# A change to a kernel

A Trainium2 kernel in raw Bass. Each change is traced through the code before it is run; then its result is given, and at the end why.

## The inputs

From the reference program:

~~~python
kernel_name = 'mk_prb_d1_jaxref_r4_42e5b3'
~~~

The reference program's inputs, by name, type and shape:

~~~text
L0_attn_x: float32 [8, 512, 256]
L0_attn_in_proj_w: float32 [512, 256]
L0_attn_in_proj_b: float32 [512]
L0_attn_conv_w: float32 [256, 1, 4]
L0_attn_conv_b: float32 [256]
L0_attn_bc_w: float32 [32, 256]
L0_attn_bc_b: float32 [32]
L0_attn_dt_w: float32 [256, 256]
L0_attn_dt_b: float32 [256]
L0_attn_A_log: float32 [256, 16]
L0_attn_D: float32 [256]
L0_attn_out_w: float32 [256, 256]
L0_attn_out_b: float32 [256]
L0_attn_ln_g: float32 [256]
L0_attn_ln_b: float32 [256]
L0_ffn_rw1: float32 [256, 256]
L0_ffn_rb1: float32 [256]
L0_ffn_rw2: float32 [256, 8]
L0_ffn_rb2: float32 [8]
L0_ffn_we1: float32 [8, 256, 1024]
L0_ffn_be1: float32 [8, 1024]
L0_ffn_we2: float32 [8, 1024, 256]
L0_ffn_be2: float32 [8, 256]
~~~

## The kernel

This version passes the check below. Parts that the changes do not touch are left out, as marked.

~~~python
from contextlib import ExitStack
import concourse.bass as bass
from concourse import mybir
from concourse.alu_op_type import AluOpType as ALU
ACT = mybir.ActivationFunctionType
AX = mybir.AxisListType
F32 = mybir.dt.float32
BF16 = mybir.dt.bfloat16
I32 = mybir.dt.int32
P = 128
B, L, D = 8, 512, 256
KD = D // P
NST, TAPS = 16, 4
E, H, TOPK = 8, 1024, 2
KH = H // P
TOK = B * L
TT = TOK // P
TB = L // P
EPS = 1e-5
MT = TOPK * TOK // P + E - 1
STEPS = 9
assert STEPS * B - 1 == MT
MC = MT + 3
PARTS = 96
BW = H + D
C_INB, C_CW, C_CB, C_DTB, C_D, C_AL, C_RB1, C_BCB, NCOL = 0, 4, 12, 14, 16, 18, 50, 52, 53
W_IN, W_BC, W_DT, W_OUT, NW = 0, 512, 608, 864, 1120
K_ID, K_IOTA, K_J, K_128, K_RST, K_TOK, K_PAD, NK = 0, 128, 256, 256 + MC, 288 + MC, 544 + MC, 576 + MC, 577 + MC
def held(eng, value):
    return value if isinstance(value, int) else eng.to_reg(value)
def build(nc, x, cols, rows, wmix, wroute, brows, we1, we2, consts, constb, out):
    ctx = ExitStack()
    with ctx:
        def sb(name, shape, dt=F32):
            return ctx.enter_context(nc.sbuf_tensor(name, shape, dt))
        def sem(name):
            return ctx.enter_context(nc.semaphore(name))
        psum = {n: ctx.enter_context(nc.psum_tensor("ps_" + n, [P, 512], F32))
                for n in ("up0", "up1", "tr0", "tr1", "yx", "bb", "bc", "fr")}
        xn_d = nc.dram_tensor("xn_scratch", [TOK, D], F32, kind="Internal").ap()
        xnt_d = nc.dram_tensor("xnt_scratch", [B * P, KD * L], F32, kind="Internal").ap()
# ... lines 42 to 70 left out
        sp = sb("sp", [P, KD, L])
# ... lines 72 to 81 left out
        RSQ = 12
# ... lines 83 to 98 left out
        def flat(a):
            return a.rearrange("p k l -> p (k l)")
# ... lines 101 to 106 left out
        ti1 = head[:, 10 * TT:11 * TT].bitcast(I32)
        rowb = flat(sp[:, :, :])[:, 384:384 + D + E]
        ks = flat(u[:, :, :])[:, 0:NK - P]
        tri = flat(u[:, :, :])[:, NK - P:NK - P + P // 2].bitcast(BF16)
        ones = flat(u[:, :, :])[:, NK - P // 2:NK].bitcast(BF16)
        spare = w2.rearrange("p e k d -> p (e k d)")[0:PARTS, (E - 1) * KH * D:(E - 1) * KH * D + BW]
        stage0, stage1 = spare[:, 0:H], spare[:, H:BW]
        xtb = [xnt, xc]
        rv = [gs, dtt]
        rt = y
        wr = th[:, 0:KD * 264].rearrange("p (k n) -> p k n", k=KD)
        logit = xtok[:, 0, :].rearrange("p (t e) -> p t e", e=E)
        x_v = x.rearrange("(b j p) d -> b p j d", p=P, j=TB)
        xn_v = xn_d.rearrange("(b j p) d -> b p j d", p=P, j=TB)
        out_v = out.rearrange("(b j p) d -> b p j d", p=P, j=TB)
        xnt_v = xnt_d.rearrange("(b p) (k l) -> b p k l", p=P, k=KD)
        s_l2 = sem("s_l2")
        nslot_big = xtok[:, :, :].rearrange("p j f -> p (j f)")[:, 0:E * MC]
        XP = 4
        s_x = [sem(f"s_x{q}") for q in range(XP)]
# ... lines 127 to 129 left out
        s_xn = sem("s_xn")
        s_res = sem("s_res")
        s_xnw = [sem(f"s_xnw{q}") for q in range(2)]
        s_acc = sem("s_acc")
        s_xtw = [sem(f"s_xtw{q}") for q in range(2)]
        s_wm = sem("s_wm")
        s_k2 = sem("s_k2")
        s_brow = sem("s_brow")
        s_pb = sem("s_pb")
        s_brd = sem("s_brd")
        s_tr = sem("s_tr")
# ... lines 141 to 146 left out
        s_lg2 = sem("s_lg2")
        s_const2 = sem("s_const2")
        s_scaled = sem("s_scaled")
        with nc.Block() as block:
# ... lines 151 to 157 left out
                def store(h, q):
                    sync.wait_ge(s_xn, h * 8 + 4 * q + 4)
                    sync.dma_start(xn_v[h * 2 + q], xnb[q]).then_inc(s_xnw[q], 16)
                    sync.wait_ge(s_xt, h * 4 + 2 * q + 2)
                    sync.dma_start(xnt_v[h * 2 + q], xtb[q]).then_inc(s_xtw[q], 16)
                with sync.Fori(0, B // 2) as i:
                    for q in range(2):
                        store(i, q)
                for q in range(2):
                    sync.wait_ge(s_xnw[q], 16 * B // 2)
                    sync.wait_ge(s_xtw[q], 16 * B // 2)
            @block.gpsimd
            def _(pool):
                for r in range(3):
                    pool.dma_start(spare[32 * r:32 * r + 32, :], brows).then_inc(s_brow, 16)
                with pool.Fori(0, B // 2) as i:
                    for q in range(2):
                        n = i * 2 + q
                        xa = xall[:, bass.ts(n, TB), :]
                        normed, summed = held(pool, n * 4 + 4), held(pool, n * 2 + 1)
                        pool.wait_ge(s_const2, 48)
                        pool.wait_ge(s_xn, normed)
                        pool.tensor_tensor(xa, xa, xnb[q], ALU.add).then_inc(s_res, 1)
                        pool.wait_ge(s_const2, 48)
                        pool.wait_ge(s_res, summed)
                        pool.tensor_tensor(xa, xa, rowb[:, 0:D].unsqueeze(1).to_broadcast([P, TB, D]),
                                           ALU.add).then_inc(s_res, 1)
                        pool.wait_ge(s_res, n * 2 + 2)
                        pool.dma_start(out_v[n], xa).then_inc(s_acc, 16)
                pool.wait_ge(s_acc, 16 * B)
            @block.vector
            def _(dve):
                def tokens(first, last, c):
                    n = TT // XP
                    for piece in range(first, last):
                        dve.wait_ge(s_x[piece], 16)
                        for t in range(piece * n, piece * n + n):
                            dve.bn_stats(stat1[:, t, :], xall[:, t, :]).then_inc(s_st, 1)
                        dve.wait_ge(s_st, piece * n + n)
                        for t in range(piece * n, piece * n + n):
                            dve.bn_aggr(mv1[:, t, :], stat1[:, t, :]).then_inc(s_ag, 1)
                    dve.wait_ge(s_ag, last * n)
                    at = slice(first * n, last * n)
                    rsqrt(dve, rstd1[:, at], mv1[:, at, 1], ti1[:, at], tf1[:, at], s_rs, c)
                def norm(h, q):
                    if h > 0:
                        dve.wait_ge(s_xnw[q], h * 16)
                        dve.wait_ge(s_tr, (h * 2 + q) * 2 - 2)
                        dve.wait_ge(s_res, (h * 2 + q) * 2 - 2)
                    for j in range(TB):
                        t = (h * 2 + q) * TB + j
                        dve.tensor_scalar(xnb[q][:, j, :], xall[:, t, :], mv1[:, t, 0:1], rstd1[:, t:t + 1], ALU.subtract, ALU.mult).then_inc(s_xn, 1)
                def hidden(h, q):
                    for m in range(KD):
                        dve.wait_ge(s_rt, h * 4 + 2 * q + m + 1)
                        dve.scalar_tensor_tensor(rv[q][:, m, :], rt[:, m, :], 1.0, rv[q][:, m, :],
                                                 ALU.add, ALU.mult).then_inc(s_rs2, 1)
                tokens(0, 1, 0)
                norm(0, 0)
                norm(0, 1)
                tokens(1, 2, RSQ)
                dve.wait_ge(s_const, 48)
                dve.tensor_scalar(wr[:, :, 256:264], wr[:, :, 256:264], 0.5, None, ALU.mult).then_inc(s_scaled, 1)
                dve.tensor_scalar(dhalf[:, :], col[:, C_D:C_D + KD], 0.5, None, ALU.mult).then_inc(s_scaled, 1)
# ... lines 222 to 233 left out
            def _(pe):
                def turn(h, q):
                    pe.wait_ge(s_xn, h * 8 + 4 * q + 4)
                    pe.wait_ge(s_xt, h * 4 + 2 * q)
                    for k in range(KD):
                        ps = psum[f"up{k}"]
                        for j in range(TB):
                            mm = pe.transpose(ps[:, j * P:(j + 1) * P], xnb[q][:, j, k * P:(k + 1) * P], ident[:, :])
                        mm.then_inc(s_tr, 1)
                def route(h, q):
                    pe.wait_ge(s_xt, h * 4 + 2 * q + 2)
                    pe.wait_ge(s_rv, h * 4 + 2 * q)
                    for m in range(KD):
                        for k in range(KD):
                            mm = pe.matmul(psum[f"tr{m}"][:, :], wr[:, k, m * P:(m + 1) * P], xtb[q][:, k, :],
                                           start=(k == 0), stop=(k == KD - 1))
                        mm.then_inc(s_rm, 1)
                def logits(h, q):
                    pe.wait_ge(s_rs2, h * 4 + 2 * q + 2)
                    pe.wait_ge(s_lg, h * 2 + q)
                    for j in range(TB):
                        for k in range(KD):
                            mm = pe.matmul(psum["yx"][:, j * E:(j + 1) * E], rv[q][:, k, j * P:(j + 1) * P],
                                           wr[:, k, 256:264], start=(k == 0), stop=(k == KD - 1))
                    mm.then_inc(s_lg2, 1)
# ... lines 259 to 274 left out
            def _(act):
                act.dma_start(ident[:, :], consts[:, K_ID:K_ID + P]).then_inc(s_const, 16)
                act.dma_start(wr, wroute).then_inc(s_const, 16)
                act.dma_start(col[:, :], cols).then_inc(s_const, 16)
                act.dma_start(gam[:, :], rows[0:D].partition_broadcast(P)).then_inc(s_const2, 16)
                act.dma_start(rowb, rows[D:2 * D + E].partition_broadcast(P)).then_inc(s_const2, 16)
                act.dma_start(sel[:, :], constb[0:PARTS, 2 * P:2 * P + 32]).then_inc(s_const2, 16)
                act.dma_start(wm[:, :, :], wmix).then_inc(s_wm, 16)
                act.dma_start(ks, consts[:, P:NK]).then_inc(s_k2, 16)
                act.dma_start(flat(u[:, :, :])[:, NK - P:NK].bitcast(BF16), constb[:, 0:2 * P]).then_inc(s_k2, 16)
                def copy_xt(h, q):
                    act.wait_ge(s_xtw[q], h * 16)
                    for k in range(KD):
                        act.wait_ge(s_tr, h * 4 + 2 * q + k + 1)
                        act.activation(xtb[q][:, k, :], psum[f"up{k}"][:, :], ACT.Copy).then_inc(s_xt, 1)
                def hidden(h, q):
                    act.wait_ge(s_rs2, h * 4 + 2 * q)
                    for m in range(KD):
                        act.wait_ge(s_rm, h * 4 + 2 * q + m + 1)
                        act.activation(rv[q][:, m, :], psum[f"tr{m}"][:, :], ACT.Identity,
                                       bias=col[:, C_RB1 + m:C_RB1 + m + 1]).then_inc(s_rv, 1)
                        act.wait_ge(s_rv, h * 4 + 2 * q + m + 1)
                        act.activation(rt[:, m, :], rv[q][:, m, :], ACT.Tanh, scale=0.5).then_inc(s_rt, 1)
                def copy_logits(h, q):
                    act.wait_ge(s_lg2, h * 2 + q + 1)
                    act.activation(logit[:, bass.ts(h * 2 + q, TB), :],
                                   psum["yx"][:, 0:TB * E].rearrange("p (j e) -> p j e", e=E),
                                   ACT.Copy).then_inc(s_lg, 1)
                act.wait_ge(s_const, 48)
# ... lines 304 to 324 left out
        KT = TOPK * TT
        pv = th[:, 256:1024].rearrange("p (n c) -> p n c", c=KT)
        slotf, af, bf, idv, wv, l01, e2 = (pv[:, i, :] for i in range(7))
        sloti, ai, bi = (pv[:, i, :].bitcast(I32) for i in range(7, 10))
        em = pv[:, 10, :]
        cnt, nt, sinc, st = em[:, 0:8], em[:, 8:16], em[:, 16:24], em[:, 24:32]
        st128, unit = em[:, 32:40], em[:, 40:48]
        CH = 8
        NCH = KT // CH
        ob = [ring[:, q, :, :].rearrange("p k (a c) -> p (k a) c", c=P) for q in range(2)]
        pair = [a.rearrange("p b k l -> p (b k l)") for a in (da[:, :, :, :], gd[:, :, :, :])]
        oa = [a[:, 2 * CH * MC:3 * CH * MC].rearrange("p (a c) -> p a c", c=MC) for a in pair]
        ov = [a[:, 0:2 * CH * MC].rearrange("p (a v c) -> p a v c", v=2, c=MC) for a in pair]
        s_dch = sem("s_dch")
        s_l = sem("s_l")
        s_e2 = sem("s_e2")
        s_both = sem("s_both")
        s_cum = sem("s_cum")
        s_val = sem("s_val")
        s_ob = sem("s_ob")
        s_obh = sem("s_obh")
        s_oa = sem("s_oa")
        s_ov = sem("s_ov")
        s_idm = sem("s_idm")
        s_tab = sem("s_tab")
        s_sum = sem("s_sum")
        s_dafree = sem("s_dafree")
        s_an = sem("s_an")
        s_an0 = sem("s_an0")
        s_xnt = sem("s_xnt")
        s_xtok = sem("s_xtok")
        s_frdy = sem("s_frdy")
        s_ffree = sem("s_ffree")
        s_gt = sem("s_gt")
        s_gs = sem("s_gs")
        s_tap0 = sem("s_tap0")
# ... lines 361 to 365 left out
        s_bcf = sem("s_bcf")
# ... lines 367 to 398 left out
        CT = KD * (TAPS - 1)
        IN = 8
        NU = NST // IN
# ... lines 402 to 405 left out
        FS = 8
        F_OUT_LAST = F_OUT - 5
        def positive(n):
            return not isinstance(n, int) or n > 0
        with nc.Block() as block:
            @block.sync
            def _(sync):
                def load_xnt(b):
                    sync.wait_ge(s_frdy, b * FS - FS + F_G1 + 1)
                    sync.dma_start(xnt, xnt_v[b]).then_inc(s_xnt, 16)
                def load_xtok(b):
                    sync.wait_ge(s_acc, (b + B) * 16)
                    sync.dma_start(xtok[:, :, :], xn_v[b]).then_inc(s_xtok, 16)
# ... lines 419 to 432 left out
            def _(pool):
                def gather(j):
                    if positive(j):
                        pool.wait_ge(s_xg, j * 16)
                    pool.tensor_copy(gcur[:, :], gid[:, bass.ds(j, 1)]).then_inc(s_gc, 1)
                    this, last = held(pool, j + 1), held(pool, j)
                    pool.wait_ge(s_tab, 2)
                    pool.wait_ge(s_gc, this)
                    if positive(j):
                        pool.wait_ge(s_xtr, last)
                    pool.indirect_dma_start(xg[:, :], None, xn_d[:, :],
                                            bass.IndirectOffsetOnAxis(ap=gcur[:, :], axis=0)).then_inc(s_xg, 16)
                def scatter(s, b, i):
                    if positive(s):
                        pool.wait_ge(s_sct, s * 16)
                    if i == 4:
                        pool.wait_ge(s_acc, (b + B) * 16)
                    pool.tensor_copy(scur[:, :], sid[:, bass.ds(s, 1)]).then_inc(s_sc, 1)
                    this = held(pool, s + 1)
                    pool.wait_ge(s_tab, 2)
                    pool.wait_ge(s_sc, this)
                    pool.wait_ge(s_y, this)
                    pool.indirect_dma_start(out[:, :], bass.IndirectOffsetOnAxis(ap=scur[:, :], axis=0), yo[:, :], None,
                                            bounds_check=TOK - 1, oob_is_err=False,
                                            compute_op=ALU.add).then_inc(s_sct, 16)
                def add_state(b, i, r):
                    g = b * NST + i * NU + r
                    if i == 0 and r == 0:
                        pool.wait_ge(s_y0, (b + 1) * KD)
                    if positive(g):
                        pool.wait_ge(s_sum, g)
                    pool.wait_ge(s_hc, g + 1)
                    pool.tensor_tensor(y[:, :, :], y[:, :, :], ring[:, r, :, :], ALU.add).then_inc(s_sum, 1)
                def finish(b, tiles):
                    pool.wait_ge(s_zn, (b + 1) * TB)
                    pool.tensor_tensor(xtok[:, :, :], xtok[:, :, :],
                                       gam[:, :].unsqueeze(1).to_broadcast([P, TB, D]), ALU.mult).then_inc(s_zg, 1)
                    pool.wait_ge(s_sct, tiles * 16)
                    pool.wait_ge(s_zg, b + 1)
                    pool.dma_start(out_v[b], xtok[:, :, :], accum_op=ALU.add).then_inc(s_acc, 16)
                def step(b, i, prev=None, last=False):
                    s = b * STEPS + i
                    if i < IN:
                        add_state(b, i, 0)
                    if not (last and i >= STEPS - 4):
                        gather(s + 3)
                    if not (last and i == STEPS - 1):
                        scatter(s, b, i)
                    if i < IN:
                        add_state(b, i, 1)
                    if i == 3 and prev is not None:
                        finish(prev, s + 1)
                pool.wait_ge(s_brow, 48)
                n = [0]
                def link(ins):
                    n[0] += 1
                    ins.then_inc(s_pb, 1)
                    pool.wait_ge(s_pb, n[0])
                for part, (st_, lo, hi) in enumerate(((stage0, 0, H), (stage1, H, BW))):
                    bp = bpart[:, lo:hi]
                    link(pool.tensor_copy(bp, st_))
                    link(pool.tensor_tensor(st_, st_, bp, ALU.subtract))
                    link(pool.tensor_copy(bp[32:64, :], st_[32:64, :]))
                    link(pool.tensor_copy(bp[64:96, :], st_[64:96, :]))
                    pool.tensor_tensor(bp[64:96, :], st_[64:96, :], bp[64:96, :], ALU.subtract).then_inc(s_brd, 1)
                    pool.wait_ge(s_brd, part + 1)
                def weights_in(i, q, first=False):
                    placed, rows_in = held(pool, i * 2 + q - 1), held(pool, i * 2 + q + 1)
                    pool.wait_ge(s_val, 1)
                    if not first:
                        pool.wait_ge(s_idm, placed)
                    pool.wait_ge(s_oa, rows_in)
                    pool.tensor_tensor(ov[q][:, :, 1, :], oa[q],
                                       wv[:, bass.ts(i * 2 + q, CH)].unsqueeze(2).to_broadcast([P, CH, MC]),
                                       ALU.mult).then_inc(s_ov, 1)
                weights_in(0, 0, True)
                weights_in(0, 1, True)
                with pool.Fori(1, NCH // 2) as i:
                    weights_in(i, 0)
                    weights_in(i, 1)
                pool.wait_ge(s_acc, 16 * B)
                pool.wait_ge(s_tab, 2)
                for j in range(3):
                    gather(j)
                for i in range(4):
                    step(0, i)
                with pool.Fori(0, B - 1) as b:
                    for i in range(4, STEPS):
# ... lines 521 to 530 left out
            def _(act):
# ... lines 532 to 546 left out
                def gate_in(b, m, f):
                    if positive(b) and m == 0:
                        act.wait_ge(s_yg, b)
                    act.wait_ge(s_frdy, f + 1)
                    act.activation(gs[:, m, :], psum["fr"][:, :], ACT.Identity,
                                   bias=col[:, C_INB + KD + m:C_INB + KD + m + 1]).then_inc(s_ffree, 1)
                    act.wait_ge(s_dtt, b + 1)
                    act.wait_ge(s_ffree, f + 1)
                    act.activation(sp[:, m, :], gs[:, m, :], ACT.Tanh, scale=0.5).then_inc(s_gt, 1)
                def conv_tanh(b):
                    for m in range(KD):
                        act.wait_ge(s_tap, (b + 1) * CT)
                        act.activation(xsv[:, m, :], xc[:, m, :], ACT.Tanh, scale=0.5).then_inc(s_ct, 1)
                def bc_in(b, f):
                    if positive(b):
                        act.wait_ge(s_gs, b * KD)
                    else:
                        act.wait_ge(s_dch, 1)
                    act.wait_ge(s_frdy, f + 1)
                    if positive(b):
                        act.wait_ge(s_bcp, b)
                    act.activation(bcf, psum["fr"][0:PARTS, :], ACT.Identity,
                                   bias=col[0:PARTS, C_BCB:C_BCB + 1]).then_inc(s_bcf, 1)
                    act.activation(bcnext[:, :], psum["fr"][0:PARTS, :], ACT.Identity,
                                   bias=col[0:PARTS, C_BCB:C_BCB + 1]).then_inc(s_ffree, 1)
                def dt_in(b, m, f):
                    act.wait_ge(s_frdy, f + 1)
                    if m == 1:
                        act.wait_ge(s_part, b * 4 + 4)
                    act.activation(sp[:, m, :], psum["fr"][:, :], ACT.Abs,
                                   bias=col[:, C_DTB + m:C_DTB + m + 1]).then_inc(s_sp, 1)
                    act.activation(xsv[:, m, :], psum["fr"][:, :], ACT.Identity,
                                   bias=col[:, C_DTB + m:C_DTB + m + 1]).then_inc(s_ffree, 1)
                def exp_dt(b):
                    act.wait_ge(s_sp, b * 4 + 2)
                    act.activation(sp[:, :, :], sp[:, :, :], ACT.Exp, scale=-1.0).then_inc(s_sp, 1)
                def ln_dt(b):
                    act.wait_ge(s_sp, b * 4 + 3)
                    act.activation(sp[:, :, :], sp[:, :, :], ACT.Ln, bias=1.0).then_inc(s_sp, 1)
                    act.activation(scrap[:, :], col[:, 0:1], ACT.Exp)
                def start_sum(b):
                    if positive(b):
                        act.wait_ge(s_z1, b)
                    else:
                        act.wait_ge(s_tab, 2)
                    for m in range(KD):
                        act.activation(y[:, m, :], xc[:, m, :], ACT.Copy, scale=dhalf[:, m:m + 1]).then_inc(s_y0, 1)
                def decay(b, i, r):
                    g = b * NST + i * NU + r
                    if i == 0 and r == 0:
                        act.wait_ge(s_dtt, b + 1)
                    act.wait_ge(s_dafree, g + 1)
                    for k in range(KD):
                        n = i * NU + r
                        act.activation(da[:, r, k, 1:], dtt[:, k, 1:], ACT.Exp,
                                       scale=aneg[:, k, n:n + 1]).then_inc(s_da, 1)
                def copy_x(j):
                    act.wait_ge(s_xtr, j + 1)
                    if positive(j):
                        act.wait_ge(s_up, j * 2)
                    act.activation(xgt[:, :, :], tr_x.rearrange("p (k c) -> p k c", k=KD), ACT.Copy).then_inc(s_xtc, 1)
                def tanh_h(j, h):
                    act.wait_ge(s_up, j * 2 + h + 1)
                    if h == 0 and positive(j):
                        act.wait_ge(s_t, j * 2)
                    act.activation(th[:, h * 512:(h + 1) * 512], psum[f"up{h}"][:, :], ACT.Tanh,
                                   scale=0.5).then_inc(s_th, 1)
                def copy_h(j):
                    for h in range(2):
                        act.wait_ge(s_t, j * 2 + h + 1)
                        if h == 0 and positive(j):
                            act.wait_ge(s_dn, j)
                        act.activation(ht[:, 4 * h:4 * h + 4, :],
                                       psum[f"tr{h}"][:, :].rearrange("p (k c) -> p k c", c=P), ACT.Copy,
                                       scale=0.5).then_inc(s_ht, 1)
                def weigh(j):
                    act.wait_ge(s_dn, j + 1)
                    if positive(j):
                        act.wait_ge(s_sct, j * 16)
                    act.activation(yo[:, :], yx_y, ACT.Copy, scale=wslot[:, bass.ds(j, 1)]).then_inc(s_y, 1)
                def normalise(b):
                    act.wait_ge(s_nb, b + 1)
                    for j in range(TB):
                        act.activation(xtok[:, j, :], xtok[:, j, :], ACT.Identity, scale=rstd[:, j:j + 1],
                                       bias=rt_t[:, j:j + 1]).then_inc(s_zn, 1)
# ... lines 632 to 697 left out
            def _(dve):
# ... lines 699 to 702 left out
                def conv(b, m):
                    dve.wait_ge(s_tap0, b * KD + m + 1)
                    w = C_CW + TAPS * m
                    at = b * CT + (TAPS - 1) * m
                    for t in range(1, TAPS):
                        if t > 1:
                            dve.wait_ge(s_tap, at + t - 1)
                        dve.scalar_tensor_tensor(xc[:, m, :], xs[:, m, t:t + L], col[:, w + t:w + t + 1], xc[:, m, :],
                                                 ALU.mult, ALU.add).then_inc(s_tap, 1)
                def gate(b, m):
                    dve.wait_ge(s_gt, b * KD + m + 1)
                    dve.scalar_tensor_tensor(gs[:, m, :], sp[:, m, :], 1.0, gs[:, m, :], ALU.add,
                                             ALU.mult).then_inc(s_gs, 1)
                def conv_act(b):
                    for m in range(KD):
                        dve.wait_ge(s_ct, b * KD + m + 1)
                        dve.scalar_tensor_tensor(xc[:, m, :], xsv[:, m, :], 1.0, xc[:, m, :], ALU.add,
                                                 ALU.mult).then_inc(s_xv, 1)
                def bc_parts(b, f):
                    dve.wait_ge(s_bcf, b + 1)
                    dve.wait_ge(s_ffree, f + 1)
                    dve.tensor_tensor(bcf, bcf, bcnext[:, :], ALU.subtract).then_inc(s_part, 1)
                    dve.wait_ge(s_part, b * 4 + 1)
                    for r in (1, 2):
                        dve.tensor_copy(bcnext[32 * r:32 * r + 32, :], bcf[32 * r:32 * r + 32, :]).then_inc(s_part, 1)
                    dve.wait_ge(s_part, b * 4 + 3)
                    dve.tensor_tensor(bcnext[64:96, :], bcf[64:96, :], bcnext[64:96, :], ALU.subtract).then_inc(s_part, 1)
                def take_bc(b):
                    if positive(b):
                        dve.wait_ge(s_bcr, b * NST)
                    dve.wait_ge(s_part, b * 4 + 4)
                    dve.tensor_copy(bcpart[:, :], bcnext[:, :]).then_inc(s_bcp, 1)
                def inputs(b):
                    if positive(b):
                        dve.wait_ge(s_da, b * NST * KD)
                    dve.wait_ge(s_sp, b * 4 + 4)
                    dve.scalar_tensor_tensor(dtt[:, :, :], xsv, 0.0, sp[:, :, :], ALU.max, ALU.add).then_inc(s_dtt, 1)
                    dve.wait_ge(s_dtt, b + 1)
                    dve.scalar_tensor_tensor(u[:, :, :], xc, 0.5, dtt[:, :, :], ALU.mult, ALU.mult).then_inc(s_u, 1)
                def hidden(j, h):
                    dve.wait_ge(s_th, j * 2 + h + 1)
                    dve.scalar_tensor_tensor(th[:, h * 512:(h + 1) * 512], th[:, h * 512:(h + 1) * 512], 1.0,
                                             psum[f"up{h}"][:, :], ALU.add, ALU.mult).then_inc(s_hs, 1)
                def times_b(b, i, r):
                    g = b * NST + i * NU + r
                    if i == 0 and r == 0:
                        dve.wait_ge(s_u, b + 1)
                    dve.wait_ge(s_bb, g + 1)
                    if positive(g - 1):
                        dve.wait_ge(s_sum, g - 1)
                    dve.tensor_tensor(ring[:, r, :, :], u[:, :, :],
                                      psum["bb"][:, :].unsqueeze(1).to_broadcast([P, KD, L]),
                                      ALU.mult).then_inc(s_um, 1)
# ... lines 756 to 768 left out
                def gated(b):
                    dve.wait_ge(s_sum, (b + 1) * NST)
                    dve.wait_ge(s_gs, (b + 1) * KD)
                    dve.scalar_tensor_tensor(y[:, :, :], y[:, :, :], 0.5, gs[:, :, :], ALU.mult,
                                             ALU.mult).then_inc(s_yg, 1)
                def add_xn(b, f):
                    dve.wait_ge(s_xtok, b * 16 + 16)
                    dve.wait_ge(s_frdy, f + 1)
                    dve.tensor_tensor(xtok[:, 0:2, :], xtok[:, 0:2, :],
                                      psum["fr"][:, :].rearrange("p (j d) -> p j d", j=2), ALU.add).then_inc(s_ffree, 1)
                    dve.wait_ge(s_o1, b + 1)
                    dve.tensor_tensor(xtok[:, 2:4, :], xtok[:, 2:4, :],
                                      psum["bc"][:, :].rearrange("p (j d) -> p j d", j=2), ALU.add).then_inc(s_z1, 1)
                def statistics(b, f):
                    dve.wait_ge(s_ffree, f + 1)
                    dve.wait_ge(s_z1, b + 1)
                    for j in range(TB):
                        dve.bn_stats(stat[:, j, :], xtok[:, j, :]).then_inc(s_zs, 1)
                    counted = held(dve, b * TB + TB)
                    dve.wait_ge(s_an, 2)
                    dve.wait_ge(s_zs, counted)
                    for j in range(TB):
                        dve.bn_aggr(mv[:, j, :], stat[:, j, :]).then_inc(s_za, 1)
                def invert(b):
                    dve.wait_ge(s_za, b * TB + TB)
                    rsqrt(dve, rstd[:, :], mv[:, :, 1], rt_i[:, :], rt_t[:, :], s_zr, b * RSQ)
                    dve.scalar_tensor_tensor(rt_t[:, :], mv[:, :, 0], -1.0, rstd[:, :], ALU.mult,
                                             ALU.mult).then_inc(s_nb, 1)
# ... lines 797 to 828 left out
                def link(ins):
                    steps[0] += 1
                    ins.then_inc(s_dch, 1)
                    dve.wait_ge(s_dch, steps[0])
                dve.wait_ge(s_k2, 32)
                dve.wait_ge(s_const2, 48)
                link(dve.tensor_tensor(lg, logit.rearrange("p t e -> p e t"),
                                       rowb[:, D:D + E].unsqueeze(2).to_broadcast([P, E, TT]), ALU.add))
                link(dve.memset(rank, 0.0))
                for j in range(E):
                    one = lg[:, j:j + 1, :]
                    if j > 0:
                        dve.tensor_tensor(beats[:, 0:j, :], one.to_broadcast([P, j, TT]), lg[:, 0:j, :], ALU.is_gt).then_inc(s_l2, 1)
                    if j < E - 1:
                        dve.tensor_tensor(beats[:, j + 1:E, :], one.to_broadcast([P, E - 1 - j, TT]),
                                          lg[:, j + 1:E, :], ALU.is_ge).then_inc(s_l2, 1)
                    if 0 < j < E - 1:
# ... lines 846 to 856 left out
                for k, top in enumerate((top0, top1)):
                    link(dve.tensor_scalar(top, rank, float(k), None, ALU.is_equal))
                    link(dve.tensor_tensor(tmp, top, lg, ALU.mult))
                    link(dve.tensor_reduce(af[:, k * TT:(k + 1) * TT], tmp.rearrange("p e t -> p t e"), AX.X, ALU.add))
# ... lines 861 to 867 left out
                link(dve.tensor_copy(cnt, incl[:, :, TT - 1]))
                link(dve.tensor_tensor(tmp, cnt.unsqueeze(2).to_broadcast([P, E, TT]),
                                       k_128.unsqueeze(1).to_broadcast([P, E, TT]), ALU.is_gt))
                link(dve.tensor_reduce(nt, tmp, AX.X, ALU.add))
                link(dve.memset(unit, 1.0))
# ... lines 873 to 875 left out
                link(dve.tensor_tensor(slot, slot, psum["bb"][:, 0:256].rearrange("p (e t) -> p e t", e=E), ALU.add))
                link(dve.tensor_tensor(slot, slot, st128.unsqueeze(2).to_broadcast([P, E, TT]), ALU.add))
                for k, top in enumerate((top0, top1)):
                    link(dve.tensor_tensor(tmp, top, slot, ALU.mult))
                    link(dve.tensor_reduce(slotf[:, k * TT:(k + 1) * TT], tmp.rearrange("p e t -> p t e"), AX.X, ALU.add))
                link(dve.tensor_copy(sloti, slotf))
                link(dve.tensor_single_scalar(ai, sloti, 7, ALU.logical_shift_right))
                link(dve.tensor_single_scalar(bi, sloti, P - 1, ALU.bitwise_and))
                link(dve.tensor_copy(af, ai))
                link(dve.tensor_copy(bf, bi))
                link(dve.tensor_tensor(idv.rearrange("p (k t) -> p k t", k=TOPK),
                                       k_tok.unsqueeze(1).to_broadcast([P, TOPK, TT]),
                                       bf.rearrange("p (k t) -> p k t", k=TOPK), ALU.subtract))
                dve.wait_ge(s_e2, 1)
                link(dve.tensor_scalar(l01[:, TT:2 * TT], e2[:, 0:TT], 1.0, None, ALU.add))
                link(dve.reciprocal(wv[:, 0:TT], l01[:, TT:2 * TT]))
                dve.tensor_tensor(wv[:, TT:2 * TT], e2[:, 0:TT], wv[:, 0:TT], ALU.mult).then_inc(s_val, 1)
                def one_hot(i, q, first=False):
                    if not first:
                        dve.wait_ge(s_ov, i * 2 + q - 1)
                    dve.tensor_tensor(oa[q], k_j.unsqueeze(1).to_broadcast([P, CH, MC]),
                                      af[:, bass.ts(i * 2 + q, CH)].unsqueeze(2).to_broadcast([P, CH, MC]),
                                      ALU.is_equal).then_inc(s_oa, 1)
                    if not first:
                        dve.wait_ge(s_idm, i * 2 + q - 1)
                    dve.tensor_tensor(ob[q], k_iota.unsqueeze(1).to_broadcast([P, CH, P]),
                                      bf[:, bass.ts(i * 2 + q, CH)].unsqueeze(2).to_broadcast([P, CH, P]),
                                      ALU.is_equal).then_inc(s_obh, 1)
                    dve.wait_ge(s_oa, i * 2 + q + 1)
                    dve.tensor_tensor(ov[q][:, :, 0, :], oa[q],
                                      idv[:, bass.ts(i * 2 + q, CH)].unsqueeze(2).to_broadcast([P, CH, MC]),
                                      ALU.mult).then_inc(s_ob, 1)
                conv_act(0)
                one_hot(0, 0, True)
                one_hot(0, 1, True)
                bc_parts(0, 2)
                take_bc(0)
                with dve.Fori(1, NCH // 2) as i:
                    one_hot(i, 0)
                    one_hot(i, 1)
                big = nslot_big.rearrange("p (c e) -> p c e", e=E)
                link(dve.tensor_tensor(big, st.unsqueeze(1).to_broadcast([P, MC, E]),
                                       k_j.unsqueeze(2).to_broadcast([P, MC, E]), ALU.is_le))
                link(dve.tensor_reduce(wslot[:, :], big, AX.X, ALU.add))
                link(dve.tensor_scalar(te_i[:, :], wslot[:, :], -1.0, None, ALU.add))
                dve.wait_ge(s_idm, NCH)
                ids = psum["up0"][:, 0:MC]
                link(dve.tensor_scalar(sid[:, :], ids, k_pad, None, ALU.add))
                dve.tensor_copy(wslot[:, :], psum["up0"][:, MC:2 * MC]).then_inc(s_tab, 1)
                dve.tensor_scalar(gid[:, :], ids, k_pad, float(TOK - 1), ALU.add, ALU.min).then_inc(s_tab, 1)
                for r in range(2):
# ... lines 927 to 944 left out
            def _(pe):
                def project(at, rows_out, f, src):
                    if positive(f):
                        pe.wait_ge(s_ffree, f)
                    for k in range(KD):
                        mm = pe.matmul(psum["fr"][0:rows_out, :], wm[:, k, at:at + rows_out], src[:, k, :],
                                       start=(k == 0), stop=(k == KD - 1))
                    mm.then_inc(s_frdy, 1)
                def proj_in(b, m, f):
                    if m == 0:
                        pe.wait_ge(s_xnt, b * 16 + 16)
                    project(W_IN + m * P, P, f, xnt)
                def proj_bc(b, f):
                    pe.wait_ge(s_xv, b * KD + KD)
                    project(W_BC, PARTS, f, xc)
                def proj_dt(m, f):
                    project(W_DT + m * P, P, f, xc)
                def proj_out(b, f):
                    pe.wait_ge(s_yg, b + 1)
                    pe.wait_ge(s_ffree, f)
                    for o, (bank, ready) in enumerate((("fr", s_frdy), ("bc", s_o1))):
                        for c in range(2):
                            j = 2 * o + c
                            dst = psum[bank][:, c * D:(c + 1) * D]
                            pe.matmul(dst, sel[:, E:E + 1].to_broadcast([PARTS, P]), bpart[:, H:BW],
                                      start=True, stop=False)
                            for k in range(KD):
# ... lines 972 to 974 left out
                def spread_b(b, i, r):
                    g, n = b * NST + i * NU + r, i * NU + r
                    if i == 0 and r == 0:
                        pe.wait_ge(s_bcp, b + 1)
                    if positive(g):
                        pe.wait_ge(s_um, g)
                    pe.matmul(psum["bb"][:, :], sel[:, n:n + 1].to_broadcast([PARTS, P]), bcpart[:, :],
                              start=True, stop=True).then_inc(s_bb, 1)
                def spread_c(b, i, r):
                    g, n = b * NST + i * NU + r, i * NU + r + NST
                    if positive(g):
                        pe.wait_ge(s_hc, g)
                        if i == 0 and r == 0:
                            pe.wait_ge(s_z1, b)
                    pe.matmul(psum["bc"][:, :], sel[:, n:n + 1].to_broadcast([PARTS, P]), bcpart[:, :],
                              start=True, stop=True).then_inc(s_bcr, 1)
                def turn_x(j):
                    pe.wait_ge(s_xg, j * 16 + 16)
                    if positive(j - 1):
                        pe.wait_ge(s_ht, j * 2 - 2)
                    for k in range(KD):
                        mm = pe.transpose(tr_x[:, k * P:(k + 1) * P], xg[:, k * P:(k + 1) * P], ident[:, :])
                    mm.then_inc(s_xtr, 1)
                def expert(j):
                    return pe.value_load(te_i[0:1, bass.ds(j, 1)], min_val=0, max_val=E - 1)
                def up(j, e, h):
                    if h == 0:
                        pe.wait_ge(s_xtc, j + 1)
                        if positive(j):
                            pe.wait_ge(s_hs, j * 2)
                    cs = slice(h * 512, (h + 1) * 512)
                    pe.matmul(psum[f"up{h}"][:, :], sel[:, bass.ds(e, 1)].to_broadcast([PARTS, P]), bpart[:, cs],
                              start=True, stop=False)
                    for k in range(KD):
                        mm = pe.matmul(psum[f"up{h}"][:, :], xgt[:, k, :], w1[:, bass.ds(e, 1), k, cs],
                                       start=False, stop=(k == KD - 1))
                    mm.then_inc(s_up, 1)
                def turn_h(j, followed=True):
                    for h in range(2):
                        if h == 0 and positive(j):
                            pe.wait_ge(s_ht, j * 2)
                        if h == 1 and followed:
                            pe.wait_ge(s_xtc, j + 2)
                        pe.wait_ge(s_hs, j * 2 + h + 1)
                        for c in range(4):
                            at = (4 * h + c) * P
                            mm = pe.transpose(psum[f"tr{h}"][:, c * P:(c + 1) * P], th[:, at:at + P], ident[:, :])
                        mm.then_inc(s_t, 1)
                def down(j, e, half):
                    if half == 0:
                        pe.wait_ge(s_ht, j * 2 + 2)
                        if positive(j):
                            pe.wait_ge(s_y, j)
                        pe.matmul(yx_y, sel[:, bass.ds(e, 1)].to_broadcast([PARTS, P]), bpart[:, H:BW],
                                  start=True, stop=False)
                    for k in range(half * KH // 2, (half + 1) * KH // 2):
                        mm = pe.matmul(yx_y, ht[:, k, :], w2[:, bass.ds(e, 1), k, :], start=False, stop=(k == KH - 1))
                    if half == 1:
                        mm.then_inc(s_dn, 1)
# ... lines 1034 to 1067 left out
                        spread_c(b, i, 1)
                    if i == 8:
                        proj_out(b, f + (F_OUT_LAST if last else F_OUT))
                    if first_layer:
                        turn_h(s + 1, followed=not (last and i >= STEPS - 3))
                proj_in(0, 0, 0)
                proj_in(0, 1, 1)
                pe.wait_ge(s_both, 1)
                pe.matmul(psum["bb"][:, 0:256], tri, both, start=True, stop=True).then_inc(s_cum, 1)
                pe.matmul(psum["bc"][:, 0:256], ones, both, start=True, stop=True).then_inc(s_cum, 1)
                def place(i, q, a, first, last):
                    return pe.matmul(psum["up0"][:, 0:2 * MC], ob[q][:, a, :],
                                     ov[q][:, a, :, :].rearrange("p v c -> p (v c)"), start=first, stop=last)
                def chunk(i, q, first, last):
                    pe.wait_ge(s_ob, i * 2 + q + 1)
                    pe.wait_ge(s_ov, i * 2 + q + 1)
                    for a in range(CH):
                        mm = place(i, q, a, first and a == 0, last and a == CH - 1)
                    mm.then_inc(s_idm, 1)
                proj_bc(0, 2)
                chunk(0, 0, True, False)
                proj_dt(0, 3)
                chunk(0, 1, False, False)
                proj_dt(1, 4)
                with pe.Fori(1, NCH // 2 - 1) as i:
                    chunk(i, 0, False, False)
                    chunk(i, 1, False, False)
                chunk(NCH // 2 - 1, 0, False, False)
                chunk(NCH // 2 - 1, 1, False, True)
                turn_x(0)
                pe.wait_ge(s_tab, 2)
# ... lines 1099 to 1115 left out
_ORDER = ("x", "cols", "rows", "wmix", "wroute", "brows", "we1", "we2", "consts", "constb")
def kernel(**inputs):
# ... lines 1118 to 1122 left out
    def by_part(v):
        return v.reshape(-1, P).T
    def rows_of(w):
        return w.reshape(KD, P, -1).transpose(1, 0, 2)
# ... lines 1127 to 1148 left out
    lay["consts"] = np.concatenate([
        np.eye(P, dtype=np.float32), one * p, one * np.arange(MC, dtype=np.float32),
        one * (P * np.arange(TT, dtype=np.float32)), one * reset,
        p[:, None] + P * np.arange(TT, dtype=np.float32) - TOK, p[:, None] + TOK], axis=1)
# ... lines 1153 to 1156 left out
    for name in _ORDER:
        v = np.ascontiguousarray(lay[name])
        arrays[f"in_{name}"] = v
        args.append(nc.dram_tensor(f"in_{name}", v.shape, mybir.dt.from_np(v.dtype), kind="ExternalInput").ap())
    res = nc.dram_tensor("out_0", (TOK, D), F32, kind="ExternalOutput").ap()
# ... lines 1162 to 1165 left out
~~~

## The check

Each version is built for the chip and then run in the instruction-level simulator with its race detector on. The run must end, and the outputs must be finite and agree with the reference within bounds. A version can fail by a data race, a semaphore race, a deadlock, NaN or inf, wrong values, a read of memory that it has not written, or a refusal by the build. The simulator fills memory that was never written with NaN and refuses most reads of bytes that still belong to an earlier tile. The race detector takes semaphore waits and drains, with what follows from them, as order. Queue order serves between TensorE's matmuls and transposes, except in the row-tile case below; on another engine it does not order a compute instruction's write after an earlier compute instruction's read, whatever the distance. It also counts as data races, when nothing orders them, two engines on one PSUM bank and 32-partition quadrant, reads included; two matmuls from different row tiles of one tiling mode into one bank and quadrant; and two Pool instructions in which different Q7 cores both read or both write the same 16 partitions, the cores being counted from each operand's start partition. A wait on an engine's compute instruction covers its earlier compute instructions. Most reads of SBUF or PSUM bytes last written under another tensor's name are refused, padding included.

## Change 1, to the kernel above

~~~diff
--- before.py
+++ after.py
@@ -174,15 +174,11 @@
                     for q in range(2):
                         n = i * 2 + q
                         xa = xall[:, bass.ts(n, TB), :]
-                        normed, summed = held(pool, n * 4 + 4), held(pool, n * 2 + 1)
-                        pool.wait_ge(s_const2, 48)
+                        normed = held(pool, n * 4 + 4)
+                        pool.wait_ge(s_brow, 48)
                         pool.wait_ge(s_xn, normed)
                         pool.tensor_tensor(xa, xa, xnb[q], ALU.add).then_inc(s_res, 1)
-                        pool.wait_ge(s_const2, 48)
-                        pool.wait_ge(s_res, summed)
-                        pool.tensor_tensor(xa, xa, rowb[:, 0:D].unsqueeze(1).to_broadcast([P, TB, D]),
-                                           ALU.add).then_inc(s_res, 1)
-                        pool.wait_ge(s_res, n * 2 + 2)
+                        pool.wait_ge(s_res, n + 1)
                         pool.dma_start(out_v[n], xa).then_inc(s_acc, 16)
                 pool.wait_ge(s_acc, 16 * B)
             @block.vector
@@ -203,7 +199,7 @@
                     if h > 0:
                         dve.wait_ge(s_xnw[q], h * 16)
                         dve.wait_ge(s_tr, (h * 2 + q) * 2 - 2)
-                        dve.wait_ge(s_res, (h * 2 + q) * 2 - 2)
+                        dve.wait_ge(s_res, h * 2 + q - 1)
                     for j in range(TB):
                         t = (h * 2 + q) * TB + j
                         dve.tensor_scalar(xnb[q][:, j, :], xall[:, t, :], mv1[:, t, 0:1], rstd1[:, t:t + 1], ALU.subtract, ALU.mult).then_inc(s_xn, 1)
@@ -342,7 +338,7 @@
         s_cum = sem("s_cum")
         s_val = sem("s_val")
         s_ob = sem("s_ob")
-        s_obh = sem("s_obh")
+        s_oi = [sem(f"s_oi{q}") for q in range(2)]
         s_oa = sem("s_oa")
         s_ov = sem("s_ov")
         s_idm = sem("s_idm")
@@ -483,11 +479,15 @@
                     if i == 3 and prev is not None:
                         finish(prev, s + 1)
                 pool.wait_ge(s_brow, 48)
+                pool.wait_ge(s_const2, 48)
                 n = [0]
                 def link(ins):
                     n[0] += 1
                     ins.then_inc(s_pb, 1)
                     pool.wait_ge(s_pb, n[0])
+                for r in range(3):
+                    rows_e = stage1[32 * r:32 * r + E, :]
+                    link(pool.tensor_tensor(rows_e, rows_e, rowb[32 * r:32 * r + E, 0:D], ALU.add))
                 for part, (st_, lo, hi) in enumerate(((stage0, 0, H), (stage1, H, BW))):
                     bp = bpart[:, lo:hi]
                     link(pool.tensor_copy(bp, st_))
@@ -502,6 +502,10 @@
                     if not first:
                         pool.wait_ge(s_idm, placed)
                     pool.wait_ge(s_oa, rows_in)
+                    if q == 1:
+                        pool.tensor_tensor(ov[q][:, :, 0, :], oa[q],
+                                           idv[:, bass.ts(i * 2 + q, CH)].unsqueeze(2).to_broadcast([P, CH, MC]),
+                                           ALU.mult).then_inc(s_oi[1], 1)
                     pool.tensor_tensor(ov[q][:, :, 1, :], oa[q],
                                        wv[:, bass.ts(i * 2 + q, CH)].unsqueeze(2).to_broadcast([P, CH, MC]),
                                        ALU.mult).then_inc(s_ov, 1)
@@ -893,6 +897,7 @@
                 def one_hot(i, q, first=False):
                     if not first:
                         dve.wait_ge(s_ov, i * 2 + q - 1)
+                        dve.wait_ge(s_oi[q], i)
                     dve.tensor_tensor(oa[q], k_j.unsqueeze(1).to_broadcast([P, CH, MC]),
                                       af[:, bass.ts(i * 2 + q, CH)].unsqueeze(2).to_broadcast([P, CH, MC]),
                                       ALU.is_equal).then_inc(s_oa, 1)
@@ -900,11 +905,12 @@
                         dve.wait_ge(s_idm, i * 2 + q - 1)
                     dve.tensor_tensor(ob[q], k_iota.unsqueeze(1).to_broadcast([P, CH, P]),
                                       bf[:, bass.ts(i * 2 + q, CH)].unsqueeze(2).to_broadcast([P, CH, P]),
-                                      ALU.is_equal).then_inc(s_obh, 1)
-                    dve.wait_ge(s_oa, i * 2 + q + 1)
-                    dve.tensor_tensor(ov[q][:, :, 0, :], oa[q],
-                                      idv[:, bass.ts(i * 2 + q, CH)].unsqueeze(2).to_broadcast([P, CH, MC]),
-                                      ALU.mult).then_inc(s_ob, 1)
+                                      ALU.is_equal).then_inc(s_ob, 1)
+                    if q == 0:
+                        dve.wait_ge(s_oa, i * 2 + 1)
+                        dve.tensor_tensor(ov[q][:, :, 0, :], oa[q],
+                                          idv[:, bass.ts(i * 2, CH)].unsqueeze(2).to_broadcast([P, CH, MC]),
+                                          ALU.mult).then_inc(s_oi[0], 1)
                 conv_act(0)
                 one_hot(0, 0, True)
                 one_hot(0, 1, True)
@@ -1080,6 +1086,7 @@
                                      ov[q][:, a, :, :].rearrange("p v c -> p (v c)"), start=first, stop=last)
                 def chunk(i, q, first, last):
                     pe.wait_ge(s_ob, i * 2 + q + 1)
+                    pe.wait_ge(s_oi[q], i + 1)
                     pe.wait_ge(s_ov, i * 2 + q + 1)
                     for a in range(CH):
                         mm = place(i, q, a, first and a == 0, last and a == CH - 1)
~~~

### Trace

1. Hunks in the diff's order.
- Block 1 Pool loop: one add per trip instead of two; `s_const2` wait becomes `s_brow`; `s_res` counts 1 per n.
- `norm`: the `s_res` threshold becomes `h * 2 + q - 1`.
- Semaphores: `s_obh` is replaced by the pair `s_oi`.
- Block 2 Pool head: waits for `s_const2`, then three adds of `rowb[32r:32r+E, 0:D]` into `stage1`, each linked on `s_pb`.
- `weights_in`: for q = 1 Pool also writes `ov[1][:, :, 0, :]` and increments `s_oi[1]`.
- `one_hot`: new wait on `s_oi[q]`; `s_ob` moves to the `ob` write; the `idv` product stays on Vector for q = 0 only.
- `chunk`: new wait on `s_oi[q]`.

2. Block 1 counts. For n = 0 Pool adds, `s_res` = 1, and the store waits for n + 1 = 1. For n = 7 it waits for 8. `norm(h, q)` with n = 2h + q overwrites `xnb[q]`, last read by add n − 2. With n = 2 the wait is for 1, so add 0 is done; with n = 7 it is for 6, so adds 0 to 5 are done. That is exactly the reader required. `s_acc` still reaches 16·B. The `s_brow` wait of 48 is met by three Pool DMAs of 16 each issued before the loop.

3. Does dropping the block 1 `s_const2` wait leave a reader of `gam`, `rowb` or `sel` uncovered? Vector has `dve.wait_ge(s_const2, 48)` before the `lg` add, Pool has the new wait, and the tensor engine's printed first uses of `sel` follow `s_bcp` or `s_tab`, which come from Vector after its wait. Covered.

4. Are the values kept? The row `rowb[:, 0:D]` was added once per token. Now it is added to rows 0 to 7 of each of the three copies of the expert bias. `down` adds that bias, `weigh` scales it by `wslot`, and the two weights are 1/(1+e2) and e2/(1+e2), with sum 1. Row E, used by `proj_out`, is left alone. The three-part split still works because all three copies get the same addition. Numerically the fold is right.

5. Legality of the new Pool adds: partitions start at 0, 32 and 64 with 8 rows, both operands are in SBUF at the same start, and each is followed by a wait on `s_pb`. The Trainium skill's GPSIMD page warns that consecutive Pool instructions are no barrier between cores; the `link` waits supply one here. `stage1` was filled by the `brows` DMAs, closed by `pool.wait_ge(s_brow, 48)`.

6. The one-hot pipeline. For i = 1, q = 1: Vector waits `s_ov` ≥ 2, `s_oi[1]` ≥ 1, so both Pool reads of `oa[1]` from chunk 1 are done before it is overwritten. Pool waits `s_idm` ≥ 2, so the tensor engine has read `ov[1]` of chunk 1, and `s_oa` ≥ 4, so the new `oa[1]` is there. `chunk(1, 1)` waits `s_ob` ≥ 4, `s_oi[1]` ≥ 2, `s_ov` ≥ 4. For q = 0, Vector's `idv` product waits `s_oa` ≥ 2i + 1 and comes after its `s_idm` wait; `s_oi[0]` guards the next `oa[0]` write. The last pair, i = 3, follows the same pattern. Each semaphore has one incrementing engine.

7. Pool's new read of `idv`: Vector writes it before the increment of `s_val`, and Pool waits `s_val` ≥ 1 first. The two Pool products write disjoint v planes of `ov[1]` from the same start partition. No cycle appears: `one_hot(0, 1)` waits for nothing from Pool.

8. The moved read of `rowb`: how long do its bytes live in block 2? `rowb = flat(sp[:, :, :])[:, 384:384 + D + E]` covers columns 384 to 647 of `sp`. The D part is columns 384 to 639, so 512 to 639 lie in `sp[:, 1, :]`. Before the change, block 2's printed code read only columns 640 to 647, in Vector's first linked add.

9. Who writes `sp` early in block 2? `dt_in(0, 0, 3)` needs `s_frdy` ≥ 4, from `proj_dt(0, 3)`, which the tensor engine issues after `chunk(0, 0)`; that chunk waits `s_ov` ≥ 1, which Pool gives after its linked adds. That writer is ordered.

10. Is `bcf` also in `sp`? Its definition is among the left-out lines, but the printed waits point to its place. `bc_in` waits for b = 0 on `s_dch` ≥ 1, exactly the completion of Vector's add that reads `rowb[:, D:D + E]`. For b > 0 it waits `s_gs` ≥ b·KD, when `gate` has finished reading `sp`. `dt_in` waits, only for m = 1, on `s_part` ≥ 4b + 4, the end of `bc_parts`' use of `bcf`, before writing `sp[:, 1, :]`. All three fit `bcf` being rows 0 to 95 of `sp[:, 1, :]`, columns 512 to 1023, which overlaps `rowb` in columns 512 to 647.

11. Is Pool's read at partitions 0–7, 32–39, 64–71, columns 512 to 639, ordered before ScalarE's write `act.activation(bcf, psum["fr"][0:PARTS, :], ...)` in `bc_in(0, 2)`? That write waits `s_dch` ≥ 1 (Vector), and `s_frdy` ≥ 3. The latter comes from `proj_bc(0, 2)`, which waits `s_xv` ≥ 2 (Vector's `conv_act(0)`) and `s_ffree` ≥ 2 (ScalarE). In the tensor engine's printed order, `proj_bc(0, 2)` stands before `chunk(0, 0)`, so no wait on `s_ov` has been passed. Vector's chain up to `conv_act(0)` waits on `s_k2`, `s_const2`, `s_dch`, `s_cum`-style results and `s_e2`; no printed line there waits on `s_pb`, `s_brd` or `s_ov`. `one_hot`'s first Pool wait comes in the loop, later still.

12. So Pool's three reads of `rowb` and ScalarE's `bcf` write have no connecting wait in the printed lines. The Trainium skill's architecture page says engines run in parallel and are ordered only by semaphores. In time the Pool adds probably finish well before `bc_in(0, 2)`, so values would likely come out right, but the detector takes order from waits, not from time. The removed block 1 add had been closed off by the end of block 1; the moved read has no such closure.

13. Weighing: the counts, the fold and the one-hot handover hold. The fault is the read of the D part of `rowb` moved into the second block, where ScalarE reuses those bytes as `bcf` behind a guard that covers Vector's read only. It rests on the inferred place of `bcf` and on no unseen wait on Pool. The forecast is a data race between Pool's read and ScalarE's write in `sp`.

Verdict before the run: it fails with a data race (chance of passing: 13 in 100).

### Result

The version failed with a data race.

~~~text
RaceCondition: Single-core race (core 0)
WRITE(sp) without proper synchronization with prior op READ(sp) which is Pool instruction #28, but this WRITE is only synchronized with Pool instructions through #27.
Prior Instruction I-759 :  PL TensorTensor wait:S[s_const2]>=48 out=[dt.float32@w2_set+15360:[[16384, 8], [1, 256]]] in=[dt.float32@w2_set+15360:[[16384, 8], [1, 256]], dt.float32@sp_set+384:[[1024, 8], [1, 256]]] op=AluOpType.add  update:S[s_pb]++1
Current Instruction I-1435 : ACT Activation wait:S[s_frdy]>=3 out=[dt.float32@sp_set+512:[[1024, 96], [1, 512]]] in=[dt.float32@ps_fr_set:[[512, 96], [1, 512]], dt.float32@col_set+52:[[53, 96], [1, 1]], 1, 0] func=ActivationFunctionType.Identity  update:S[s_bcf]++1
~~~

## Trying a fix

Steps 11 and 12 found it: Pool #28 (I-759) is the first of the three linked adds, and I-1435 is the `bcf` write, ordered only through #27. `bc_in(0, 2)` must wait for all three, `s_pb` ≥ 3; beside `s_dch`, that guards the first overwrite.

~~~diff
--- before.py
+++ after.py
@@ -567,4 +567,5 @@
                     else:
                         act.wait_ge(s_dch, 1)
+                        act.wait_ge(s_pb, 3)
                     act.wait_ge(s_frdy, f + 1)
                     if positive(b):
~~~

The first three `link` calls raise `s_pb` to 3, so all reads of `rowb[:, 0:D]` precede the `bcf` write. Later increments follow Pool's own wait for 3, so the semaphore is safe. Pool's adds need only `s_brow`, `s_const2` and `s_pb`, hence no cycle. `dt_in(0, 0, 3)` was already ordered through `s_ov`. The remaining risk is a second fault in the one-hot handover or a left-out line; the printed counts hold, so passing is likely. Chance of passing: 86 in 100.

The patched version passed the check.

The pass confirms that the wait for three linked adds closes the reported race, and the check finds no second fault behind it; the patched version was not run on a chip. The patch cures the fault and keeps the whole change. It holds the first `bcf` write, and what ScalarE issues after it, until the three adds are done. The same wait on Vector, before the add that gives `s_dch` its first count, would reach ScalarE too, through `s_dch`; that form was not run. That `bc_in(0, 2)` is the first overwrite of these bytes rests partly on left-out lines.

## Why change 1 failed

Engines are ordered only by semaphores (the Trainium skill's architecture page), so each reader of reused bytes on another engine needs a path of waits, direct or through a third engine, to the next writer. Before the change, `pool.wait_ge(s_acc, 16 * B)` and the end of the first block closed Pool's read. A chip has the same hazard: a late add would take `bcf` values as bias. Whether the timing ever brings it about is not run.

The trace in hindsight. The forecast of the trace was right. Step 11 decided it: it followed both waits of `bc_in(0, 2)` and found neither reaching Pool's adds. Step 10 inferred the place of `bcf` from the waits, and the message bears it out. Step 3's closing for the tensor engine and step 11's account of Vector's chain rested partly on left-out lines. The failing run settles the doubt over an unseen wait on Pool for this write. The pass of the patched version bears out steps 2, 4 and 6 on the counts, the fold and the one-hot handover as far as the check tests them.

To carry over. When a read of an aliased view is moved to another engine or a later block, list every later writer of the underlying bytes and check that waits, direct or through another engine, order the new reader before it, not only the old one.
